# A change to a kernel

A Trainium2 kernel in raw Bass. Each change is traced through the code before it is run; then its result is given, and at the end why.

## The kernel

This version passes the check below. Parts that the changes do not touch are left out, as marked.

~~~python
from contextlib import ExitStack
import concourse.bass as bass
# ... lines 3 to 8 stand in the diff
AX = mybir.AxisListType
P = 128
B, N, C = 4, 2048, 256
H, DH = 16, 16
HALF = DH // 2
G = B * H
# ... lines 15 to 17 left out
FH = FF // 2
BLK = 16
CT = C // P
CHUNK = 512
CHUNKS = N // CHUNK
NCH = B * CHUNKS
KT = N // P
# ... lines 25 to 33 stand in the diff
BELOW = 1.0 + 2.0 ** -22
# ... lines 35 to 50 stand in the diff
    def __init__(self, eng, i):
        self.eng, self.i, self.products = eng, i, {}
    def __mul__(self, k):
        if k not in self.products:
            self.products[k] = self.eng.snap(self.i * k)
        return self.products[k]
class At:
    def __init__(self, i, c):
        self.i, self.c, self.u = i, c, c % UNROLL
    def times(self, k, plus=0):
        return self.i * (UNROLL * k) + (self.c * k + plus)
    def back(self, steps):
        return At(self.i, self.c - steps)
    def static(self, c):
        return isinstance(self.i, int) and self.c == c
    def quad(self, k, plus=0):
        return self.i * k + (self.c // UNROLL * k + plus)
# ... lines 68 to 73 stand in the diff
    last = total // UNROLL * UNROLL
    def straight(s):
        for lag, fn in stages:
            if 0 <= s - lag < total:
                fn(At(0, s - lag))
    if last - first < UNROLL:
        first = last = total + longest
    for s in range(first):
        straight(s)
    if last > first:
        with eng.Fori(0, (last - first) // UNROLL) as register:
            i = Turn(eng, register)
            for u in range(UNROLL):
                for lag, fn in stages:
                    fn(At(i, first + u - lag))
# ... lines 89 to 102 stand in the diff
    if alone:
        return (n.back(-8), slice(4, 8)) if isinstance(n.i, int) and n.c >= TILES - 8 else None
    return n, slice(0, 8 if n.c >= 8 else 4)
def each_head(eng, first, fn):
    turns = (G - first) // UNROLL
    for g in range(first):
# ... lines 109 to 113 left out
    for g in range(first + turns * UNROLL, G):
        fn(At(0, g))
def layer_kernel(nc, x, xT, sinT, cosT, w_qk, w_v, b_qk, b_v, w_proj, b_proj, w_gate, w_up, w_down, eye, out):
    nc.disable_value_cache = True
    ctx = ExitStack()
    with ctx:
        def sb(name, shape, dt=F32):
# ... lines 121 to 127 stand in the diff
        ps = ctx.enter_context(nc.psum_tensor("ps", [P, 8, 512], F32))
        ident = sb("ident", [P, P])
        ident16 = sb("ident16", [P, P], BF16)
        v_all = sb("v_all", [P, B * H * KT * DH])
        wgT = sb("wgT", [P, CT, FF])
        wuT = sb("wuT", [P, CT, FF])
# ... lines 134 to 144 stand in the diff
            def take(words, pattern=None, dt=F32, **dims):
                a = arena[:, at[0]:at[0] + words]
                at[0] += words
                assert at[0] <= arena_words
                if dt != F32:
                    a = a.bitcast(dt)
# ... lines 151 to 167 stand in the diff
            w_nat.append(v_all[:, w_at:w_at + words])
            w_at += words
            for small in (w_am, w_sc, w_inv):
                small.append(v_all[:, w_at:w_at + words // BLK])
# ... lines 172 to 186 stand in the diff
        sum_t = [take(KT) for _ in range(4)]
        at_r = [take(CT * P, "p (c t) -> p c t", c=CT) for _ in range(4)]
        sm_r = [take(CT * P, "p (c t) -> p c t", c=CT) for _ in range(4)]
        xr_r = [take(C) for _ in range(4)]
        y_r = [take(C) for _ in range(4)]
        x1_r = [take(C) for _ in range(4)]
# ... lines 193 to 199 left out
        std, rstd, shift, ln_t, ln_d, sums, var = (take(8) for _ in range(7))
        x_am, x_sc, x_inv = ([take(C // BLK) for _ in range(2)] for _ in range(3))
        h_am, h_sc, h_inv = ([take(FF // BLK) for _ in range(2)] for _ in range(3))
        hh_r = [v_all[:, i * FF:(i + 1) * FF] for i in range(4)]
        hm_r = [v_all[:, (4 + i) * FF:(5 + i) * FF] for i in range(2)]
        e_r = [v_all[:, (6 + i) * FF:(7 + i) * FF] for i in range(2)]
# ... lines 206 to 212 stand in the diff
        o_store = [sem(f"o_store{i}") for i in range(2)]
        inv_out = [sem(f"inv_out{i}") for i in range(4)]
        out_st = [sem(f"out_st{i}") for i in range(4)]
        w_pad, filled, w_step, w_quant, prep = (sem(n) for n in ("w_pad", "filled", "w_step", "w_quant", "prep"))
# ... lines 217 to 224 stand in the diff
        att_n, xb_done, proj_psum, y_done, y_step = (sem(n) for n in (
            "att_n", "xb_done", "proj_psum", "y_done", "y_step"))
        var_step, std_done, ln_step, x1_done = (sem(n) for n in ("var_step", "std_done", "ln_step", "x1_done"))
        xq_step, xr_step, xh_done, xhT_psum, xhT_out = (sem(n) for n in ("xq_step", "xr_step", "xh_done", "xhT_psum", "xhT_out"))
        gu_psum, e_done, h_done = (sem(n) for n in ("gu_psum", "e_done", "h_done"))
        hq_step, hr_step, hq_done, hT_psum, hT_out, dn_psum = (sem(n) for n in (
            "hq_step", "hr_step", "hq_done", "hT_psum", "hT_out", "dn_psum"))
        y2_done, y2_step, o_done = (sem(n) for n in ("y2_done", "y2_step", "o_done"))
# ... lines 233 to 237 left out
        def _(sp):
            def load_rows(dst, src, loaded):
                sp.dma_start(dst[:, 0:5, :], src[0:5 * P, :].rearrange("(r p) c -> p r c", p=P)).then_inc(loaded, 16)
                sp.dma_start(dst[0:LEFT, 5, :], src[5 * P:FF, :]).then_inc(loaded, 16)
            def load_x(n):
                wait_after(sp, v_psum, n.times(2, -2))
                sp.dma_start(xt[n.u % 2], xT.rearrange("(c p) t -> p c t", p=P)[:, :, bass.ds(n.times(CHUNK), CHUNK)]
                             ).then_inc(xt_in[n.u % 2], 16)
            sp.dma_start(wqk, w_qk.rearrange("(c p) n -> p c n", p=P)).then_inc(wa_in, 16)
            load_x(At(0, 0))
            load_rows(wg_n, w_gate, wffn_in[0])
            sp.dma_start(wv, w_v.rearrange("(c p) n -> p c n", p=P)).then_inc(wa_in, 16)
            sp.dma_start(bqk, b_qk).then_inc(wa_in, 16)
            for tab, src in ((cos_t, cosT), (sin_t, sinT)):
                for s in range(2):
                    sp.dma_start(tab[64 * s:64 * s + 64, PRE:N],
                                 src[HALF * s:HALF * s + HALF, :].unsqueeze(0).broadcast_to([8, HALF, ROPE])
                                 ).then_inc(tab_in, 16)
            load_x(At(0, 1))
            sp.dma_start(ident[:, :], eye).then_inc(ident_in, 16)
            load_rows(wu_n, w_up, wffn_in[1])
            sp.dma_start(wd_n, w_down.rearrange("(r p) f -> p r f", p=P)).then_inc(wffn_in[2], 16)
# ... lines 260 to 278 stand in the diff
            def load_first_stack(n):
# ... lines 280 to 293 stand in the diff
                        sp.dma_start(att_dram[g1, :, qb * CHUNK:(qb + 1) * CHUNK],
                                     ost[(c - 1) % 2][32 * qb:32 * qb + DH + 1, :]).then_inc(o_store[(c - 1) % 2], 16)
                if 2 <= g <= G + 1:
                    if g >= 6:
                        sp.wait_ge(inv_out[(c - 2) % 4], bm * 32 + 16 * ((c - 6) // 4 + 1))
                    sp.wait_ge(o_store[c % 2], bm * (64 * CHUNKS) + 16 * CHUNKS * ((c - 2) // 2 + 2))
                    sp.dma_start(sum_t[(c - 2) % 4], att_dram[g2, DH, :].rearrange("(p t) -> p t", p=P)
                                 ).then_inc(sum_in[(c - 2) % 4], 16)
                if g >= 3:
# ... lines 303 to 313 stand in the diff
                for c in range(8):
                    head(bm, c)
            for c in range(8):
                head(G // 8 - 1, c)
            att_v = att_dram.rearrange("(b g) r t -> b g r t", b=B)
            inv_v = inv_dram.rearrange("(b g) t -> b g t", b=B)
            def load_tile(b, q, c):
                if not isinstance(q, int):
                    sp.wait_ge(y_done, b * KT + q * 4 + (c - 3))
                for ct in range(CT):
                    heads, tokens = slice(ct * 8, ct * 8 + 8), bass.ds(q * (4 * P) + c * P, P)
                    sp.dma_start(at_r[c][:, ct], att_v[b, heads, 0:DH, tokens]).then_inc(c_in[c], 16)
                    sp.dma_start(sm_r[c][:, ct], inv_v[b, heads, tokens].unsqueeze(1).broadcast_to([8, DH, P])
                                 ).then_inc(c_in[c], 16)
                sp.dma_start(xr_r[c], x[bass.ds(b * N + q * (4 * P) + c * P, P), :]).then_inc(c_in[c], 16)
# ... lines 329 to 332 left out
            for p in range(2):
                sp.wait_ge(o_store[p], 16 * CHUNKS * (G // 2 + 1))
            for p in range(4):
                sp.wait_ge(inv_out[p], 16 * G // 4)
# ... lines 337 to 344 left out
        def _(pe):
            def transpose_weights(w):
# ... lines 347 to 352 left out
                for k, (a, r) in enumerate(groups):
                    n = 4 * w + k
                    wait_after(pe, wt_out, n - 1)
                    if w < 2:
                        for j in range(*r):
                            rows = min(P, FF - j * P)
                            mm = nc.tensor.transpose(ps[:, 6 + n % 2, (j - r[0]) * P:(j - r[0]) * P + rows],
                                                     (wg_n, wu_n)[w][0:rows, j, a * P:a * P + P], ident[0:rows, 0:rows])
                    else:
                        for j, (f0, nf) in enumerate(FK):
                            mm = nc.tensor.transpose(ps[0:nf, 6 + n % 2, j * P:j * P + P],
                                                     wd_n[:, r, a * FH + f0:a * FH + f0 + nf], ident[:, :])
                    mm.then_inc(wt_psum, 1)
            def weights(n):
# ... lines 367 to 369 left out
                if n.static(W_STEPS[2]):
# ... lines 371 to 373 left out
                    for c in range(CT):
                        mm = nc.tensor.matmul(ps[:, 6, 0:C], bv_cols[:, c], wp[:, c], start=(c == 0), stop=(c == CT - 1))
                    mm.then_inc(bias_psum, 1)
            pe.wait_ge(wa_in, 48)
            def project(n):
                p = n.u % 2
                pe.wait_ge(xt_in[p], n.quad(32, 16 * (n.u // 2 + 1)))
                for m in range(4):
                    wait_after(pe, qk_out, n.times(4, m - 3))
                    for c in range(CT):
                        mm = nc.tensor.matmul(ps[:, m, :], wqk[:, c, m * P:(m + 1) * P], xt[p][:, c],
                                              start=(c == 0), stop=(c == CT - 1))
                    mm.then_inc(qk_psum, 1)
                for v in range(2):
                    wait_after(pe, v_out, n.times(2, v - 1))
                    for t in range(2):
                        for c in range(CT):
                            mm = nc.tensor.matmul(ps[:, 4 + v, t * C:(t + 1) * C],
# ... lines 392 to 438 stand in the diff
                    pe.wait_ge(v_staged, g.times(1, 1))
                    wait_after(pe, o_out, g.times(1))
                pe.wait_ge(p_ready, g.times(TILES_S, CHUNKS * (kb + 1)))
                for qb in range(CHUNKS):
                    mm = nc.tensor.matmul(ps[32 * qb:32 * qb + 32, O_BANK, :], vs[g.u % 2][:, kb, :],
                                          pt[kb % 2][:, qb * CHUNK:(qb + 1) * CHUNK],
                                          start=(kb == 0), stop=(kb == KT - 1))
                mm.then_inc(pv_step, 1)
            def head(g):
                nxt, after = g.back(-1), g.back(-2)
                for kb in range(KT):
                    for qb in range(CHUNKS):
                        t_tile(g, kb, qb)
                        i = kb * CHUNKS + qb + AHEAD
                        if i < TILES_S and not g.static(G - 1):
# ... lines 454 to 480 stand in the diff
                for ct in range(CT):
                    mm = nc.tensor.matmul(ps[:, 0, 0:C], at_r[n.u][:, ct], wp[:, ct], start=(ct == 0), stop=(ct == CT - 1))
                mm.then_inc(proj_psum, 1)
            def xT_tile(n):
                pe.wait_ge(xh_done, n.times(1, 1))
                wait_after(pe, xhT_out, n.times(1))
                wait_after(pe, hT_out, n.times(2, -4))
                for ct in range(CT):
                    mm = nc.tensor.transpose(ps[:, 1, C + ct * P:C + (ct + 1) * P],
                                             xh_r[n.u][:, ct * P:(ct + 1) * P], ident[:, :])
                mm.then_inc(xhT_psum, 1)
            def hT_tile(n):
# ... lines 493 to 496 left out
                for bank, tiles in ((1, LESS), (6, FULL)):
                    for j, k in enumerate(tiles):
                        f0, nf = k // 3 * FH + FK[k % 3][0], FK[k % 3][1]
                        mm = nc.tensor.transpose(ps[0:nf, bank, j * P:(j + 1) * P], hh_r[n.u][:, f0:f0 + nf], ident[:, :])
                    mm.then_inc(hT_psum, 1)
            def gate_up(n):
                pe.wait_ge(xhT_out, n.times(1, 1))
                for hf in range(2):
                    wait_after(pe, h_done, n.times(2, hf - 1))
                    for ct in range(CT):
                        for w, bank in ((wgT, 2 + 2 * hf), (wuT, 3 + 2 * hf)):
                            mm = nc.tensor.matmul(ps[:, bank, 0:FH], xhT_r[n.u % 2][:, ct], w[:, ct, hf * FH:(hf + 1) * FH],
                                                  start=(ct == 0), stop=(ct == CT - 1))
                    mm.then_inc(gu_psum, 1)
            def down(n):
                wait_after(pe, y2_done, n.times(1))
                for j, k in enumerate(LESS + FULL):
# ... lines 514 to 516 left out
                    mm = nc.tensor.matmul(ps[:, 7, 0:C], hT_r[n.u % 2][0:nf, j], wdT[0:nf, k],
                                          start=(j == 0), stop=(j == 5))
                mm.then_inc(dn_psum, 1)
            run_steps(pe, TILES, [(7, xT_tile), (2, proj), (7, gate_up), (9, hT_tile), (9, down)])
        @block.scalar
        def _(act):
            def weights_out(step):
                for w in range(3):
                    if not step.static(W_STEPS[w]):
                        continue
                    for k in range(4):
# ... lines 528 to 533 left out
                        else:
# ... lines 535 to 537 left out
                            nc.scalar.activation(wdT[0:nf, 3 * hf + 2, r * P:(r + 1) * P], ps[0:nf, 6 + n % 2, 2 * P:3 * P],
                                                 ACT.Copy).then_inc(wt_out, 1)
            act.wait_ge(prep, 3)
            act.wait_ge(wa_in, 48)
            def v_out_of_psum(n):
                for v in range(2):
                    k0 = n.u * 4 + 2 * v
                    dst = v_all[:, bass.ds(n.quad(H * KT * DH), H * KT * DH)].rearrange("p (h t d) -> p t h d", h=H, t=KT)
                    nc.scalar.activation(dst[:, k0:k0 + 2], ps[:, 4 + v, :].rearrange("p (t h d) -> p t h d", t=2, h=H),
# ... lines 547 to 573 stand in the diff
                nc.scalar.activation(ost[g.u % 2], ps[:, O_BANK, :], ACT.Copy).then_inc(o_out, 1)
            def head(g):
                for kb in range(KT):
                    wait_after(act, pv_step, g.times(KT, kb - 1))
                    for qb in range(CHUNKS):
# ... lines 579 to 590 stand in the diff
            def norm1(n):
                act.wait_ge(ln_step, n.quad(LN_STEPS, LN_STEPS))
                wait_after(act, y2_done, n.times(1, -3))
                nc.scalar.activation(x1_r[n.u], y_r[n.u], ACT.Identity, bias=shift[:, n.u:n.u + 1],
                                     scale=rstd[:, n.u:n.u + 1]).then_inc(x1_done, 1)
            def norm2(n):
                act.wait_ge(ln_step, n.quad(LN_STEPS, 3 * LN_STEPS))
                wait_after(act, out_st[n.u], n.quad(16))
# ... lines 599 to 603 left out
            def xT_out(n):
                act.wait_ge(xhT_psum, n.times(1, 1))
                wait_after(act, gu_psum, n.times(2, -2))
                nc.scalar.activation(xhT_r[n.u % 2], ps[:, 1, C:2 * C].rearrange("p (c t) -> p c t", c=CT),
                                     ACT.Copy).then_inc(xhT_out, 1)
            def hT_out_of_psum(n):
# ... lines 610 to 612 left out
                nc.scalar.activation(hT_r[n.u % 2][0:nf, 0:2], ps[0:nf, 1, 0:2 * P].rearrange("p (k t) -> p k t", k=2),
                                     ACT.Copy).then_inc(hT_out, 1)
# ... lines 615 to 623 left out
            def deviation(n, alone):
                if group := norm_group(n, alone):
                    e, cols = group
                    act.wait_ge(var_step, e.quad(VAR_STEPS, VAR_STEPS))
# ... lines 628 to 634 left out
        def _(dve):
            def quantise(jobs):
# ... lines 637 to 643 left out
                for j, k in order:
                    for x, xn, m, am, sc, inv, step, at, blocks in jobs[j:j + 1]:
                        if k > 1:
                            dve.wait_ge(step, at({3: 1, 4: 2}.get(k, k - 1)))
# ... lines 648 to 672 left out
            nc.vector.tensor_scalar(bqk[:, 0:4:2], bqk[:, 0:4:2], SCALE, None, ALU.mult).then_inc(prep, 1)
            nc.vector.memset(cos_t[:, 0:PRE], 1.0).then_inc(prep, 1)
            nc.vector.memset(sin_t[:, 0:PRE], 0.0).then_inc(prep, 1)
            quantise_weights(0)
            dve.wait_ge(tab_in, 64)
            nc.vector.tensor_scalar(sin_t[0:64, PRE:N], sin_t[0:64, PRE:N], -1.0, None, ALU.mult).then_inc(prep, 1)
            dve.wait_ge(ident_in, 16)
            nc.vector.tensor_copy(ident16[:, :], ident[:, :]).then_inc(prep, 1)
            dve.wait_ge(wp_in, 48)
# ... lines 682 to 725 stand in the diff
                nc.vector.reciprocal(sum_t[g.u], sum_t[g.u]).then_inc(inverted, 1)
            each_head(dve, 3, maxima)
            for g in range(G - 3, G):
                invert_sums(At(0, g))
            dve.wait_ge(pv_step, G * KT)
            dve.wait_ge(o_out, G)
            def variance(n, alone):
# ... lines 733 to 736 left out
                at = lambda k: e.quad(VAR_STEPS, k)
# ... lines 738 to 740 left out
                if cols.stop == 8:
                    dve.wait_ge(y2_step, e.back(8).times(1, 1))
                nc.vector.tensor_tensor(g_d, g_bn[:, :, 1], g_bn[:, :, 4], ALU.subtract).then_inc(var_step, 1)
                nc.vector.tensor_tensor(g_var, g_bn[:, :, 2], g_bn[:, :, 5], ALU.add).then_inc(var_step, 1)
                nc.vector.tensor_tensor(g_sums, g_bn[:, :, 1], g_bn[:, :, 4], ALU.add).then_inc(var_step, 1)
                dve.wait_ge(var_step, at(1))
                nc.vector.tensor_tensor(g_d, g_d, g_d, ALU.mult).then_inc(var_step, 1)
                dve.wait_ge(var_step, at(2))
                nc.vector.tensor_scalar(g_var, g_var, 1.0 / C, EPS, ALU.mult, ALU.add).then_inc(var_step, 1)
                dve.wait_ge(var_step, at(5))
                nc.vector.scalar_tensor_tensor(out=g_var, in0=g_d, scalar=0.25, in1=g_var,
                                               op0=ALU.mult, op1=ALU.add).then_inc(var_step, 1)
            def inverse_std(n, alone):
# ... lines 754 to 758 left out
                def link(k, ins):
                    ins.then_inc(ln_step, 1)
                    dve.wait_ge(ln_step, e.quad(LN_STEPS, k))
                dve.wait_ge(std_done, e.quad(1, 1))
                if cols.start == 0:
                    wait_after(dve, x1_done, e.times(1, -3))
                if cols.stop == 8:
                    wait_after(dve, o_done, e.back(8).times(1, -3))
# ... lines 767 to 780 left out
            def residual2(n):
                dve.wait_ge(dn_psum, n.times(1, 1))
                wait_after(dve, o_done, n.times(1, -3))
                nc.vector.tensor_tensor(y2_r[n.u], ps[:, 7, 0:C], x1_r[n.u], ALU.add).then_inc(y2_done, 1)
# ... lines 785 to 814 left out
        def _(pool):
            nc.gpsimd.memset(wg_n[LEFT:P, 5, :], 0.0)
            nc.gpsimd.memset(wu_n[LEFT:P, 5, :], 0.0).then_inc(w_pad, 1)
            def round_weights(w):
                pool.wait_ge(w_step, 8 * w + 8)
                v, sc = w_nat[w].rearrange("p (b e) -> p b e", e=BLK), w_sc[w].unsqueeze(2)
                nc.gpsimd.tensor_tensor(w_nat[w], w_nat[w], w_m[:, 0:WIDTHS[w]], ALU.subtract).then_inc(w_quant, 1)
                pool.wait_ge(w_quant, 2 * w + 1)
                nc.gpsimd.tensor_tensor(v, v, sc.broadcast_to([P, WIDTHS[w] // BLK, BLK]), ALU.mult).then_inc(w_quant, 1)
            round_weights(0)
            pool.wait_ge(prep, 4)
            def times_sin(n):
                p = n.u % 2
# ... lines 828 to 847 stand in the diff
            for p in range(2):
                nc.gpsimd.memset(vs[p][:, :, DH + 1:], 0.0)
                mm = nc.gpsimd.memset(vs[p][:, :, DH:DH + 1], 1.0)
            mm.then_inc(b_const, 1)
            pool.wait_ge(v_out, 2 * NCH)
            pool.wait_ge(b_const, 2)
            def stage_v(g):
# ... lines 855 to 864 stand in the diff
                    pool.wait_ge(m_step, at(2))
                    nc.gpsimd.tensor_tensor(mp[p][:, q, 1], res[p][:, q], ones[:, :], ALU.mult).then_inc(m_step, 1)
                    pool.wait_ge(m_step, at(3))
                    nc.gpsimd.tensor_tensor(mp[p][:, q, 2], res[p][:, q], mp[p][:, q, 1], ALU.subtract).then_inc(m_split, 1)
                    if r == 0:
                        stage_v(g)
            each_head(pool, 1, split_maxima)
            pool.wait_ge(bias_done, 1)
            pool.wait_ge(pv_step, G * KT)
            def normalise(n):
                pool.wait_ge(c_in[n.u], n.quad(80, 80))
                nc.gpsimd.tensor_tensor(at_r[n.u], at_r[n.u], sm_r[n.u], ALU.mult).then_inc(att_n, 1)
                nc.gpsimd.tensor_tensor(xr_r[n.u], xr_r[n.u], bp_bc[:, :], ALU.add).then_inc(xb_done, 1)
            def rounded(t, m, sc, step, at, done, blocks):
                v = t.rearrange("p (b e) -> p b e", e=BLK)
                nc.gpsimd.tensor_tensor(t, t, m, ALU.subtract).then_inc(step, 1)
                pool.wait_ge(step, at)
                nc.gpsimd.tensor_tensor(v, v, sc.unsqueeze(2).broadcast_to([P, blocks, BLK]), ALU.mult).then_inc(done, 1)
# ... lines 883 to 926 left out
~~~

## The check

Each version is built for the chip and then run in the instruction-level simulator with its race detector on. The run must end, and the outputs must be finite and agree with the reference within bounds. A version can fail by a data race, a semaphore race, a deadlock, NaN or inf, wrong values, a read of memory that it has not written, or a refusal by the build. The simulator fills memory that was never written with NaN and refuses most reads of bytes that still belong to an earlier tile. The race detector takes semaphore waits and drains, with what follows from them, as order. Queue order serves between TensorE's matmuls and transposes, except in the row-tile case below; on another engine it does not order a compute instruction's write after an earlier compute instruction's read, whatever the distance. It also counts as data races, when nothing orders them, two engines on one PSUM bank and 32-partition quadrant, reads included; two matmuls from different row tiles of one tiling mode into one bank and quadrant; and two Pool instructions in which different Q7 cores both read or both write the same 16 partitions, the cores being counted from each operand's start partition. A wait on an engine's compute instruction covers its earlier compute instructions. Most reads of SBUF or PSUM bytes last written under another tensor's name are refused, padding included.

## Change 1, to the kernel above

~~~diff
--- before.py
+++ after.py
@@ -3,6 +3,7 @@
 from concourse import mybir
 F32 = mybir.dt.float32
 BF16 = mybir.dt.bfloat16
+F32R = mybir.dt.float32r
 I32 = mybir.dt.int32
 ALU = mybir.AluOpType
 ACT = mybir.ActivationFunctionType
@@ -25,9 +26,11 @@
 TILES = B * KT
 SCALE = 0.25
 EPS = 1e-5
-PARTS = 3
-STACK = 6 * DH
-ROWS = STACK + PARTS
+PARTS = 2
+STACK = 3 * DH
+MROWS = 3
+ROWS = MROWS + STACK
+SROW = 64
 UNROLL = 4
 FK = [(0, 128), (128, 128), (256, FH - 256)]
 FULL, LESS = (0, 1, 3, 4), (2, 5)
@@ -35,16 +38,18 @@
 ROUND = 1.5 * 2.0 ** 22
 EXPONENT = 0x7F800000
 TILES_S = KT * CHUNKS
+PAIRS = TILES_S // 2
 S_BANKS, T_BANKS, O_BANK = 4, 3, 7
 W_STEPS = (0, 3, 5)
-AHEAD = 4
+AHEAD = 16
+MGROUPS = 2
+M_AFTER = (26, 58)
 RING = []
 for _i in range(TILES_S):
-    RING.append(("s", _i, 0))
-    if _i == AHEAD - 1:
-        RING.append(("m", CHUNKS - 1, -1))
-    elif _i % 16 == AHEAD - 1:
-        RING.append(("m", _i // 16 - 1, 0))
+    RING.append(("t", _i))
+    if _i in M_AFTER:
+        RING.append(("m", M_AFTER.index(_i)))
+assert len(RING) % T_BANKS == 0
 VAR_STEPS = 6
 LN_STEPS = 6
 class Turn:
@@ -68,6 +73,11 @@
 def wait_after(eng, sem, value):
     if not isinstance(value, int) or value > 0:
         eng.wait_ge(sem, value)
+def run_straight(total, stages):
+    for s in range(total + max(lag for lag, _ in stages)):
+        for lag, fn in stages:
+            if 0 <= s - lag < total:
+                fn(At(0, s - lag))
 def run_steps(eng, total, stages):
     longest = max(lag for lag, _ in stages)
     first = -(-(longest + UNROLL) // UNROLL) * UNROLL
@@ -89,14 +99,9 @@
         for s in range(last, total + longest):
             straight(s)
 def ring_place(kind, i):
-    return next(q for q, (k, j, _) in enumerate(RING) if (k, j) == (kind, i))
-def t_bank(i):
-    return S_BANKS + (i % T_BANKS if i < TILES_S - 1 else 1)
-def before_in_bank(i):
-    d = 1
-    while t_bank((i - d) % TILES_S) != t_bank(i):
-        d += 1
-    return d
+    return RING.index((kind, i))
+def t_bank(q):
+    return S_BANKS + q % T_BANKS
 def norm_group(n, alone):
     if n.u != 3:
         return None
@@ -121,7 +126,7 @@
             return ctx.enter_context(nc.sbuf_tensor(name, shape, dt))
         def sem(name):
             return ctx.enter_context(nc.semaphore(name))
-        qk_dram = nc.dram_tensor("qk_parts", (B, 4, PARTS, 2, 8, HALF, N), BF16, kind="Internal").ap()
+        qk_dram = nc.dram_tensor("qk_parts", (B, 4, PARTS, 2, 8, HALF, N), F32, kind="Internal").ap()
         qk_heads = qk_dram.rearrange("b (m k) j s h d t -> (b m) k j s h d t", k=2)
         att_dram = nc.dram_tensor("att", (G, DH + 1, N), F32, kind="Internal").ap()
         inv_dram = nc.dram_tensor("inverse_sums", (G, N), F32, kind="Internal").ap()
@@ -134,11 +139,13 @@
         wdT = sb("wdT", [P, 6, C])
         wp = sb("wp", [P, CT, C])
         bp_bc = sb("bp_bc", [P, C])
-        ones = sb("ones", [P, 4])
+        ones = sb("ones", [P, 8])
         bv_t = sb("bv_t", [P, CT])[:, :]
         bv_cols = sb("bv_cols", [P, CT, P])
-        arena_words = 28440
+        arena_words = 22240
         arena = sb("arena", [P, arena_words])
+        qst = [sb(f"qst{i}", [SROW + STACK, N], F32R) for i in range(2)]
+        kst = [sb(f"kst{i}", [SROW + STACK, N], F32R) for i in range(2)]
         v_view = v_all[:, :].rearrange("p (b h t d) -> p b h t d", b=B, h=H, t=KT)
         def carve(start=0):
             at = [start]
@@ -151,17 +158,16 @@
                 return a.rearrange(pattern, **dims) if pattern else a
             return take
         take = carve()
-        q_f = [take(4 * CHUNK, "p (m t) -> p m t", m=4) for _ in range(2)]
+        qx = [take(4 * CHUNK, "p (m t) -> p m t", m=4) for _ in range(3)]
         rot = [take(4 * CHUNK, "p (m t) -> p m t", m=4) for _ in range(2)]
-        rop = [take(4 * CHUNK, "p (m t) -> p m t", m=4) for _ in range(2)]
-        part = [take(PARTS * 4 * CHUNK // 2, "p (j m t) -> p j m t", dt=BF16, j=PARTS, m=4) for _ in range(2)]
+        hi = [take(4 * CHUNK, "p (m t) -> p m t", m=4) for _ in range(2)]
         cos_t = take(N)
         sin_t = take(N)
         xt = [take(CT * CHUNK, "p (c t) -> p c t", c=CT) for _ in range(2)]
         wqk = take(CT * 2 * C, "p (c n) -> p c n", c=CT)
         wv = take(CT * C, "p (c n) -> p c n", c=CT)
         bqk = take(4)
-        phase_a_end = arena_words - (N + 2 * (KT * CHUNKS + 4 * KT))
+        phase_a_end = arena_words - 2 * (2 * KT + 4 * KT)
         WIDTHS = (6 * C, 6 * C, 2 * FF)
         w_nat, w_am, w_sc, w_inv, w_at = [], [], [], [], B * H * KT * DH // 2
         for words in WIDTHS:
@@ -172,15 +178,11 @@
                 w_at += words // BLK
         w_m = v_all[:, w_at:w_at + max(WIDTHS)]
         take = carve(phase_a_end)
-        qs, ks = [take(N // 2, dt=BF16)], [take(N // 2, dt=BF16)]
-        mx = [take(KT * CHUNKS, "p (q c) -> p q c", c=CHUNKS) for _ in range(2)]
+        mx = [take(KT * 2, "p (q c) -> p q c", c=2) for _ in range(2)]
         nm = [take(KT) for _ in range(2)]
         res = [take(KT) for _ in range(2)]
         mp = [take(KT * 2, "p (q j) -> p q j", dt=BF16, q=KT) for _ in range(2)]
         take = carve()
-        for _ in range(3):
-            qs.append(take(N // 2, dt=BF16))
-            ks.append(take(N // 2, dt=BF16))
         pt = [take(N) for _ in range(2)]
         vs = [take(KT * 32, "p (t d) -> p t d", t=KT) for _ in range(2)]
         ost = [take(CHUNK) for _ in range(2)]
@@ -206,7 +208,8 @@
         ident_in, wa_in, tab_in, wp_in = (sem(n) for n in ("ident_in", "wa_in", "tab_in", "wp_in"))
         wffn_in = [sem(f"wffn_in{i}") for i in range(3)]
         xt_in = [sem(f"xt_in{i}") for i in range(2)]
-        slot_in = [sem(f"slot_in{i}") for i in range(4)]
+        s_in = [sem(f"s_in{i}") for i in range(2)]
+        t_in = [sem(f"t_in{i}") for i in range(2)]
         sum_in = [sem(f"sum_in{i}") for i in range(4)]
         c_in = [sem(f"c_in{i}") for i in range(4)]
         parts_out = [sem(f"parts_out{i}") for i in range(2)]
@@ -217,8 +220,8 @@
         wt_psum, wt_out, b_const, bias_psum, bias_done = (sem(n) for n in (
             "wt_psum", "wt_out", "b_const", "bias_psum", "bias_done"))
         qk_psum, qk_out, v_psum, v_out = (sem(n) for n in ("qk_psum", "qk_out", "v_psum", "v_out"))
-        rot_ready, rotsin, t1_done, qr_done, p1_done, r1_done, p2_done, parts_ready = (sem(n) for n in (
-            "rot_ready", "rotsin", "t1_done", "qr_done", "p1_done", "r1_done", "p2_done", "parts_ready"))
+        rot_ready, rotsin, t1_done, qr_done, hi_done, parts_ready = (sem(n) for n in (
+            "rot_ready", "rotsin", "t1_done", "qr_done", "hi_done", "parts_ready"))
         s_psum, s_done, neg_max, m_step, m_split = (sem(n) for n in ("s_psum", "s_done", "neg_max", "m_step", "m_split"))
         mt_psum, mt_out, t_psum, p_ready = (sem(n) for n in ("mt_psum", "mt_out", "t_psum", "p_ready"))
         pv_step, v_staged, o_out, inverted = (sem(n) for n in ("pv_step", "v_staged", "o_out", "inverted"))
@@ -260,19 +263,22 @@
             sp.dma_start(wp[:, :, :], w_proj.rearrange("(c p) n -> p c n", p=P)).then_inc(wp_in, 16)
             sp.dma_start(bp_bc[:, :], b_proj.partition_broadcast(P)).then_inc(wp_in, 16)
             sp.dma_start(bv_t, b_v).then_inc(wp_in, 16)
-            def load_stack(bm, h8):
-                slot = h8 % 4
-                for i, j in enumerate((0, 0, 0, 1, 1, 2)):
-                    sp.dma_start(qs[slot][DH * i:DH * i + DH, :], qk_heads[bm, 0, j, :, h8]).then_inc(slot_in[slot], 16)
-                for i, n in ((0, 3), (3, 2), (5, 1)):
-                    sp.dma_start(ks[slot][DH * i:DH * i + DH * n, :], qk_heads[bm, 1, 0:n, :, h8]
-                                 ).then_inc(slot_in[slot], 16)
+            def load_rows_of(row, slot, bm, h8, loaded):
+                heads = qk_heads[bm]
+                q_rows, k_rows = (t[:, :].bitcast(F32) for t in (qst[slot], kst[slot]))
+                sp.dma_start(k_rows[row:row + DH, :], heads[1, 0, :, h8]).then_inc(loaded, 16)
+                sp.dma_start(k_rows[row + DH:row + 3 * DH, :], heads[1, 0:2, :, h8]).then_inc(loaded, 16)
+                sp.dma_start(q_rows[row:row + 2 * DH, :], heads[0, 0:2, :, h8]).then_inc(loaded, 16)
+                sp.dma_start(q_rows[row + 2 * DH:row + 3 * DH, :], heads[0, 0, :, h8]).then_inc(loaded, 16)
+            def load_s(bm, h8):
+                load_rows_of(SROW, h8 % 2, bm, h8, s_in[h8 % 2])
+            def load_t(bm, h8):
+                load_rows_of(MROWS, h8 % 2, bm, h8, t_in[h8 % 2])
             def store_parts(n):
                 sp.wait_ge(parts_ready, n.times(1, 1))
-                for j in range(PARTS):
-                    dst = qk_dram[n.quad(1)].rearrange("m j s h d t -> j (s h d) m t")
-                    sp.dma_start(dst[j, :, :, n.u * CHUNK:(n.u + 1) * CHUNK], part[n.u % 2][:, j]
-                                 ).then_inc(parts_out[n.u % 2], 16)
+                dst = qk_dram[n.quad(1)].rearrange("m j s h d t -> j (s h d) m t")
+                for j, part in enumerate((hi[n.c % 2], qx[n.c % 3])):
+                    sp.dma_start(dst[j, :, :, n.u * CHUNK:(n.u + 1) * CHUNK], part).then_inc(parts_out[n.c % 2], 16)
             def load_later_x(n):
                 if not n.static(0) and not n.static(1):
                     load_x(n)
@@ -280,14 +286,23 @@
                 if n.static(NCH - 3):
                     for p in range(2):
                         sp.wait_ge(parts_out[p], 16 * PARTS * CHUNKS // 2)
-                    load_stack(0, 0)
-            run_steps(sp, NCH, [(0, load_later_x), (3, store_parts), (3, load_first_stack)])
+                    load_s(0, 0)
+                    load_t(0, 0)
+                    load_s(0, 1)
+            run_straight(NCH, [(0, load_later_x), (3, store_parts), (3, load_first_stack)])
             for p in range(2):
                 sp.wait_ge(parts_out[p], 16 * PARTS * NCH // 2)
             def head(bm, c):
                 g = bm * 8 + c if isinstance(bm, int) else G // 2
-                g1, g2, g3, bm4 = (k if isinstance(bm, int) else sp.snap(k) for k in (
-                    bm * 8 + (c - 1), bm * 8 + (c - 2), bm * 8 + (c - 3), bm + (c + 4) // 8))
+                g1, g2, g3, bm_t, bm_s = (k if isinstance(bm, int) else sp.snap(k) for k in (
+                    bm * 8 + (c - 1), bm * 8 + (c - 2), bm * 8 + (c - 3), bm + (c + 1) // 8, bm + (c + 2) // 8))
+                if g < G - 1:
+                    if g >= 1:
+                        sp.wait_ge(t_psum, bm * (8 * TILES_S) + c * TILES_S)
+                    load_t(bm_t, (c + 1) % 8)
+                if g < G - 2:
+                    sp.wait_ge(s_psum, bm * (8 * PAIRS) + (c + 1) * PAIRS)
+                    load_s(bm_s, (c + 2) % 8)
                 if 1 <= g <= G:
                     sp.wait_ge(o_out, bm * 8 + c)
                     for qb in range(CHUNKS):
@@ -303,11 +318,6 @@
                     sp.wait_ge(inverted, bm * 8 + (c - 2))
                     sp.dma_start(inv_dram[g3].rearrange("(p t) -> p t", p=P), sum_t[(c - 3) % 4]
                                  ).then_inc(inv_out[(c - 3) % 4], 16)
-                if g < G - 4:
-                    sp.wait_ge(t_psum, bm * (8 * TILES_S) + (c + 1) * TILES_S)
-                    load_stack(bm4, (c + 4) % 8)
-            for h8 in range(1, 4):
-                load_stack(0, h8)
             for c in range(8):
                 head(0, c)
             with sp.Fori(1, G // 8 - 1) as bm:
@@ -392,47 +402,50 @@
                                                   xt[p][:, c, (2 * v + t) * P:(2 * v + t + 1) * P], wv[:, c],
                                                   start=(c == 0), stop=(c == CT - 1))
                     mm.then_inc(v_psum, 1)
-            run_steps(pe, NCH, [(0, project), (2, weights)])
+            run_straight(NCH, [(0, project), (2, weights)])
             pe.wait_ge(qk_out, 4 * NCH)
             pe.wait_ge(prep, 6)
-            def ring_free(g, q):
-                back = q - S_BANKS
-                if g.static(0) and back >= 0 and RING[back][2] < 0:
-                    back -= S_BANKS
-                if g.static(G):
-                    back -= S_BANKS
-                if g.static(0) and back < 0:
-                    return
-                kind, i, head_off = RING[back]
-                h = g.back((1 if back < 0 else 0) - head_off)
-                if kind == "s":
-                    pe.wait_ge(s_done, h.times(TILES_S, i + 1))
-                else:
-                    pe.wait_ge(mt_out, h.times(CHUNKS, i + 1))
             def s_tile(g, i):
+                pair = i // 2
                 if i == 0:
-                    pe.wait_ge(slot_in[g.u], g.quad(144, 144))
-                q = ring_place("s", i)
-                ring_free(g, q)
+                    pe.wait_ge(s_in[g.u % 2], g.quad(128, 64 * (g.u // 2 + 1)))
+                if i % 2 == 0 and not (g.static(0) and pair < 2):
+                    pe.wait_ge(s_done, g.times(PAIRS, pair - 1))
                 qt, kc = i // CHUNKS, i % CHUNKS
-                nc.tensor.matmul(ps[:, q % S_BANKS, :], qs[g.u][0:STACK, qt * P:(qt + 1) * P],
-                                 ks[g.u][0:STACK, kc * CHUNK:(kc + 1) * CHUNK],
-                                 start=True, stop=True).then_inc(s_psum, 1)
+                q, k = qst[g.u % 2], kst[g.u % 2]
+                mm = nc.tensor.matmul(ps[:, i % S_BANKS, :], q[SROW:SROW + STACK, qt * P:(qt + 1) * P],
+                                      k[SROW:SROW + STACK, kc * CHUNK:(kc + 1) * CHUNK], start=True, stop=True)
+                if i % 2:
+                    mm.then_inc(s_psum, 1)
+            def t_bank_free(g, q):
+                back = q - T_BANKS
+                if back >= 0 and RING[back][0] == "m" and g.static(G - 1):
+                    back -= T_BANKS
+                kind, i = RING[back]
+                h = g if back >= 0 else g.back(1)
+                if kind == "m":
+                    pe.wait_ge(mt_out, h.times(MGROUPS, MGROUPS + i + 1))
+                elif back >= 0 or not g.static(0):
+                    pe.wait_ge(p_ready, h.times(TILES_S, i + 1))
             def m_tile(g, r):
-                pe.wait_ge(m_split, g.times(CHUNKS, r + 1))
+                pe.wait_ge(m_split, g.times(MGROUPS, r + 1))
                 q = ring_place("m", r)
-                ring_free(g.back(RING[q][2]), q)
-                bank = ps[96:99, q % S_BANKS, :].bitcast(BF16)
-                for t in range(4):
-                    mm = nc.tensor.transpose(bank[:, t * P:(t + 1) * P], mp[g.u % 2][:, 4 * r + t, 0:PARTS], ident16[:, :])
+                if not g.static(0):
+                    t_bank_free(g.back(1), q)
+                bank = ps[0:MROWS, t_bank(q), :].bitcast(BF16)
+                for t in range(8):
+                    mm = nc.tensor.transpose(bank[:, t * P:(t + 1) * P], mp[g.u % 2][:, 8 * r + t, 0:MROWS], ident16[:, :])
                 mm.then_inc(mt_psum, 1)
             def t_tile(g, kb, qb):
                 i = kb * CHUNKS + qb
-                if kb == 0:
-                    pe.wait_ge(mt_out, g.times(CHUNKS, qb + 1))
-                wait_after(pe, p_ready, g.times(TILES_S, i - before_in_bank(i) + 1))
-                nc.tensor.matmul(ps[:, t_bank(i), :], ks[g.u][0:ROWS, kb * P:(kb + 1) * P],
-                                 qs[g.u][0:ROWS, qb * CHUNK:(qb + 1) * CHUNK],
+                if i == 0:
+                    pe.wait_ge(t_in[g.u % 2], g.quad(128, 64 * (g.u // 2 + 1)))
+                if i in (0, 2):
+                    pe.wait_ge(mt_out, g.times(MGROUPS, i // 2 + 1))
+                q = ring_place("t", i)
+                t_bank_free(g, q)
+                nc.tensor.matmul(ps[:, t_bank(q), :], kst[g.u % 2][0:ROWS, kb * P:(kb + 1) * P],
+                                 qst[g.u % 2][0:ROWS, qb * CHUNK:(qb + 1) * CHUNK],
                                  start=True, stop=True).then_inc(t_psum, 1)
             def pv(g, kb):
                 if kb == 0:
@@ -454,27 +467,27 @@
                             s_tile(nxt, i)
                         elif i >= TILES_S and not g.static(G - 1) and not g.static(G - 2):
                             s_tile(after, i - TILES_S)
-                    if kb % 4 == 3 and not g.static(G - 1):
-                        m_tile(nxt, kb // 4)
+                        if kb * CHUNKS + qb in M_AFTER and not g.static(G - 1):
+                            m_tile(nxt, M_AFTER.index(kb * CHUNKS + qb))
                     if kb:
                         pv(g, kb - 1)
                     elif not g.static(0):
                         pv(g.back(1), KT - 1)
-            for kind, i, head_off in RING:
-                if kind == "s":
-                    s_tile(At(0, 0), i)
-                elif not head_off:
-                    m_tile(At(0, 0), i)
+            for i in range(TILES_S):
+                s_tile(At(0, 0), i)
+                if i == TILES_S // 2 + 7:
+                    m_tile(At(0, 0), 0)
             for i in range(AHEAD):
                 s_tile(At(0, 1), i)
-            m_tile(At(0, 0), CHUNKS - 1)
+                if i == 7:
+                    m_tile(At(0, 0), 1)
             pe.wait_ge(b_const, 2)
             pe.wait_ge(v_out, 2 * NCH)
             pe.wait_ge(bias_done, 1)
             each_head(pe, 1, head)
             pv(At(0, G - 1), KT - 1)
             pe.wait_ge(o_out, G)
-            pe.wait_ge(s_done, G * TILES_S)
+            pe.wait_ge(s_done, G * PAIRS)
             def proj(n):
                 pe.wait_ge(att_n, n.times(1, 1))
                 wait_after(pe, y_done, n.times(1))
@@ -547,27 +560,27 @@
                                          ACT.Copy).then_inc(v_out, 1)
             def qk_out_of_psum(n):
                 p = n.u % 2
-                wait_after(act, t1_done, n.times(1, -1))
+                if n.c >= 3:
+                    act.wait_ge(parts_out[(n.c - 3) % 2], 16 * PARTS * ((n.c - 3) // 2 + 1))
                 for m in range(4):
                     act.wait_ge(qk_psum, n.times(4, m + 1))
-                    nc.scalar.activation(q_f[p][:, m], ps[:, m, :], ACT.Identity, bias=bqk[:, m:m + 1],
+                    nc.scalar.activation(qx[n.c % 3][:, m], ps[:, m, :], ACT.Identity, bias=bqk[:, m:m + 1],
                                          scale=1.0 if m % 2 else SCALE).then_inc(qk_out, 1)
                     if m == 0 and not n.static(0):
                         v_out_of_psum(n.back(1))
                 act.wait_ge(qk_out, n.times(4, 4))
                 wait_after(act, qr_done, n.times(1, -1))
                 for a, b in ((0, 64), (64, 0)):
-                    nc.scalar.activation(rot[p][a:a + 64], q_f[p][b:b + 64], ACT.Copy).then_inc(rot_ready, 1)
-            run_steps(act, NCH, [(0, qk_out_of_psum), (2, weights_out)])
+                    nc.scalar.activation(rot[p][a:a + 64], qx[n.c % 3][b:b + 64], ACT.Copy).then_inc(rot_ready, 1)
+            run_straight(NCH, [(0, qk_out_of_psum), (2, weights_out)])
             act.wait_ge(v_psum, 2 * NCH)
             v_out_of_psum(At(0, NCH - 1))
             act.sem_inc(o_store[0], 16 * CHUNKS)
             act.sem_inc(o_store[1], 16 * CHUNKS)
             def maxima(g, r):
-                bank = ring_place("m", r) % S_BANKS
-                act.wait_ge(mt_psum, g.times(CHUNKS, r + 1))
-                nc.scalar.activation(qs[g.u][96:99, r * CHUNK:(r + 1) * CHUNK],
-                                     ps[96:99, bank, :].bitcast(BF16)[:, 0:CHUNK], ACT.Copy).then_inc(mt_out, 1)
+                act.wait_ge(mt_psum, g.times(MGROUPS, r + 1))
+                nc.scalar.activation(qst[g.u % 2][0:MROWS, r * 2 * CHUNK:(r + 1) * 2 * CHUNK],
+                                     ps[0:MROWS, t_bank(ring_place("m", r)), :].bitcast(BF16), ACT.Copy).then_inc(mt_out, 1)
             def out_of_psum(g):
                 act.wait_ge(pv_step, g.times(KT, KT))
                 act.wait_ge(o_store[g.u % 2], g.quad(32 * CHUNKS, 16 * CHUNKS * (g.u // 2 + 1)))
@@ -579,12 +592,12 @@
                         i = kb * CHUNKS + qb
                         act.wait_ge(t_psum, g.times(TILES_S, i + 1))
                         nc.scalar.activation(pt[kb % 2][:, qb * CHUNK:(qb + 1) * CHUNK],
-                                             ps[:, t_bank(i), :], ACT.Exp).then_inc(p_ready, 1)
+                                             ps[:, t_bank(ring_place("t", i)), :], ACT.Exp).then_inc(p_ready, 1)
                         if not g.static(0) and kb == 1 and qb == 0:
                             out_of_psum(g.back(1))
-                    if kb % 4 == 3 and not g.static(G - 1):
-                        maxima(g.back(-1), kb // 4)
-            for r in range(CHUNKS):
+                        if i in M_AFTER and not g.static(G - 1):
+                            maxima(g.back(-1), M_AFTER.index(i))
+            for r in range(MGROUPS):
                 maxima(At(0, 0), r)
             each_head(act, 1, head)
             out_of_psum(At(0, G - 1))
@@ -682,44 +695,39 @@
             nc.vector.tensor_copy(bv_cols[:, :, :], bv_t.unsqueeze(2).broadcast_to([P, CT, P])).then_inc(prep, 1)
             dve.wait_ge(prep, 6)
             def times_cos(n):
-                p = n.u % 2
-                dve.wait_ge(qk_out, n.times(4, 4))
-                wait_after(dve, parts_ready, n.times(1, -1))
-                nc.vector.tensor_tensor(rop[p], q_f[p], cos_t[:, n.u * CHUNK:(n.u + 1) * CHUNK].unsqueeze(1)
+                x = qx[n.c % 3]
+                dve.wait_ge(rot_ready, n.times(2, 2))
+                nc.vector.tensor_tensor(x, x, cos_t[:, n.u * CHUNK:(n.u + 1) * CHUNK].unsqueeze(1)
                                         .broadcast_to([P, 4, CHUNK]), ALU.mult).then_inc(t1_done, 1)
-            def rope_and_first_part(n):
-                p = n.u % 2
+            def rope_and_high(n):
+                p, x = n.u % 2, qx[n.c % 3]
                 dve.wait_ge(rotsin, n.times(1, 1))
                 dve.wait_ge(t1_done, n.times(1, 1))
-                nc.vector.tensor_tensor(rop[p], rop[p], rot[p], ALU.add).then_inc(qr_done, 1)
+                nc.vector.tensor_tensor(x, x, rot[p], ALU.add).then_inc(qr_done, 1)
                 dve.wait_ge(qr_done, n.times(1, 1))
-                wait_after(dve, parts_out[p], n.quad(32 * PARTS, 16 * PARTS * (n.u // 2)))
-                nc.vector.tensor_copy(part[p][:, 0], rop[p]).then_inc(p1_done, 1)
-            def other_parts(n):
-                p = n.u % 2
-                dve.wait_ge(r1_done, n.times(1, 1))
-                nc.vector.tensor_copy(part[p][:, 1], rop[p]).then_inc(p2_done, 1)
-                dve.wait_ge(p2_done, n.times(1, 1))
-                nc.vector.tensor_tensor(part[p][:, 2], rop[p], part[p][:, 1], ALU.subtract).then_inc(parts_ready, 1)
+                if n.c >= 2:
+                    dve.wait_ge(parts_out[p], 16 * PARTS * (n.c // 2))
+                nc.vector.tensor_copy(hi[p].bitcast(F32R), x).then_inc(hi_done, 1)
             def later_weights(n):
                 for w in (1, 2):
                     if n.static(W_STEPS[w]):
                         quantise_weights(w)
-            run_steps(dve, NCH, [(1, rope_and_first_part), (2, other_parts), (0, times_cos), (0, later_weights)])
+            run_straight(NCH, [(1, rope_and_high), (0, times_cos), (0, later_weights)])
             dve.wait_ge(bias_psum, 1)
             nc.vector.tensor_tensor(bp_bc[:, :], ps[:, 6, 0:C], bp_bc[:, :], ALU.add).then_inc(bias_done, 1)
             def maxima(g):
-                for i in range(TILES_S):
-                    qt, kc = i // CHUNKS, i % CHUNKS
-                    dve.wait_ge(s_psum, g.times(TILES_S, i + 1))
-                    nc.vector.tensor_reduce(mx[g.u % 2][:, qt, kc:kc + 1], ps[:, ring_place("s", i) % S_BANKS, :], AX.X,
-                                            ALU.max).then_inc(s_done, 1)
+                for i in range(PAIRS):
+                    bank = 2 * i % S_BANKS
+                    dve.wait_ge(s_psum, g.times(PAIRS, i + 1))
+                    nc.vector.tensor_reduce(mx[g.u % 2][:, i // 2, i % 2:i % 2 + 1],
+                                            ps[:, bank:bank + 2, :].rearrange("p b t -> p (b t)"), AX.X, ALU.max
+                                            ).then_inc(s_done, 1)
                     if i % 16 == 15:
-                        dve.wait_ge(s_done, g.times(TILES_S, i + 1))
+                        dve.wait_ge(s_done, g.times(PAIRS, i + 1))
                         r = i // 16
-                        nc.vector.tensor_reduce(nm[g.u % 2][:, 4 * r:4 * r + 4], mx[g.u % 2][:, 4 * r:4 * r + 4], AX.X,
+                        nc.vector.tensor_reduce(nm[g.u % 2][:, 8 * r:8 * r + 8], mx[g.u % 2][:, 8 * r:8 * r + 8], AX.X,
                                                 ALU.max, negate=True).then_inc(neg_max, 1)
-                    if i == 47 and not (isinstance(g.i, int) and g.c < 3):
+                    if i == 23 and not (isinstance(g.i, int) and g.c < 3):
                         invert_sums(g.back(3))
             def invert_sums(g):
                 dve.wait_ge(sum_in[g.u], g.quad(16, 16))
@@ -828,20 +836,20 @@
                 pool.wait_ge(rot_ready, n.times(2, 2))
                 nc.gpsimd.tensor_tensor(rot[p], rot[p], sin_t[:, n.u * CHUNK:(n.u + 1) * CHUNK].unsqueeze(1)
                                         .broadcast_to([P, 4, CHUNK]), ALU.mult).then_inc(rotsin, 1)
-            def less_first_part(n):
-                p = n.u % 2
-                pool.wait_ge(p1_done, n.times(1, 1))
-                nc.gpsimd.tensor_tensor(rop[p], rop[p], part[p][:, 0], ALU.subtract).then_inc(r1_done, 1)
+            def low_part(n):
+                x = qx[n.c % 3]
+                pool.wait_ge(hi_done, n.times(1, 1))
+                nc.gpsimd.tensor_tensor(x, x, hi[n.u % 2], ALU.subtract).then_inc(parts_ready, 1)
             def later_weights(n):
                 for w in (1, 2):
                     if n.static(W_STEPS[w]):
                         round_weights(w)
-            run_steps(pool, NCH, [(0, times_sin), (1, less_first_part), (0, later_weights)])
+            run_straight(NCH, [(0, times_sin), (1, low_part), (0, later_weights)])
             pool.wait_ge(parts_ready, NCH)
             for p in range(2):
                 pool.wait_ge(parts_out[p], 16 * PARTS * NCH // 2)
-            for s in range(4):
-                mm = nc.gpsimd.memset(ks[s][96:99, :], 1.0)
+            for s in range(2):
+                mm = nc.gpsimd.memset(kst[s][0:MROWS, :].bitcast(F32), 1.0)
             mm.then_inc(b_const, 1)
             pool.wait_ge(b_const, 1)
             nc.gpsimd.memset(ones[:, :], 1.0)
@@ -855,10 +863,10 @@
                 nc.gpsimd.tensor_copy(vs[g.u % 2][:, :, 0:DH], v_all[:, bass.ds(g.times(KT * DH), KT * DH)]
                                       .rearrange("p (t d) -> p t d", t=KT)).then_inc(v_staged, 1)
             def split_maxima(g):
-                for r in range(CHUNKS):
-                    at = lambda k: g.times(3 * CHUNKS, 3 * r + k)
-                    p, q = g.u % 2, slice(4 * r, 4 * r + 4)
-                    pool.wait_ge(neg_max, g.times(CHUNKS, r + 1))
+                for r in range(MGROUPS):
+                    at = lambda k: g.times(3 * MGROUPS, 3 * r + k)
+                    p, q = g.u % 2, slice(8 * r, 8 * r + 8)
+                    pool.wait_ge(neg_max, g.times(MGROUPS, r + 1))
                     nc.gpsimd.tensor_tensor(mp[p][:, q, 0], nm[p][:, q], ones[:, :], ALU.mult).then_inc(m_step, 1)
                     pool.wait_ge(m_step, at(1))
                     nc.gpsimd.tensor_tensor(res[p][:, q], nm[p][:, q], mp[p][:, q, 0], ALU.subtract).then_inc(m_step, 1)
~~~

### Trace

1. Hunks in order.
   - F32R is added. PARTS becomes 2, STACK 48, ROWS 51, SROW 64, AHEAD 16, and RING is rebuilt for banks 4 to 6.
   - `run_straight`, `t_bank(q)` and F32 `qk_dram` come in. `ones` is 8 wide, `arena_words` is 22240, and `qst`/`kst` are new tensors.
   - The phase A carve gets `qx` x3, `rot` and `hi`. `mx` shrinks to two columns.
   - Semaphores `slot_in`, `p1_done`, `r1_done` and `p2_done` give way to `s_in`, `t_in` and `hi_done`.
   - SP gets `load_s`/`load_t`, new stores and new places in `head`.
   - PE gets new S, T and m tiles and a new prologue.
   - ACT, DVE and Pool follow: paired maxima, two m groups, and q/k split into high and low.

2. Space. Phase A takes 6144+4096+4096+2048+2048+2048+1024+512+4 = 22020 words. `phase_a_end` is 22240-192 = 22048. The second carve is 64+32+32+64 = 192 words and ends at 22240 exactly.
   FF is not printed. With 688 (the two-thirds width rounded to 16, which fits FK) the partition total is 512+256+65536+5504+5504+6144+2048+1024+32+8+1024+88960+32768 = 209320 B. The Trainium skill's SBUF page gives about 208 KiB usable, 212992 B. It fits.

3. Phase A buffers. Can ACT at n=3 overwrite `qx[0]` while store 0 reads it? It waits `parts_out[0]` >= 32, which is both DMAs of store 0. Could store 2 on the same semaphore fill that count? Store 2 needs `hi` of n=2, and DVE first waits `parts_out[0]` >= 32*(2//2) = 32. So the two stores are never in flight together. `times_cos` waits both `rot_ready` increments, so the ACT copies have read `qx`. `low_part` waits `hi_done`. All of this is ordered.

4. Stack loads. One load is four DMAs, 64 counts. Head 5 waits `quad(128, 64)` = 128+64 = 192, which is the third load of slot 1. `load_t(g+1)` waits `t_psum` >= 64g, so T tiles of g-1 are done. `load_s(g+2)` waits `s_psum` >= 32(g+1), so S tiles of g are done. The DMA sees `qst`/`kst` bitcast to F32, so no cast is asked of SP. The first loads need `parts_out` >= 64 on each parity, which is batch 0's four chunks. This holds.

5. Row products. k rows are k0,k0,k1 and q rows are q0,q1,q0: high·high, high·low and low·high. S uses partitions 64..111 and T uses 0..50. These are different row tiles, but S writes banks 0..3 and T banks 4..6, so they never share a bank. The `kst` rows 0..2 are memset before `b_const` 2, and PE waits for that before the first T tile.

6. Deadlock. In PE head g, S(g+2) tile 0 comes at T tile 48. SP head g issues that load before waiting on `o_out`. DVE pair 23 of S(g+1) needs the sums of head g-2, which SP loads in head g after `o_out` >= g. ACT gives that at kb 1 of head g, before T tile 31 where S tile 47 is issued. No cycle is found.

7. Ring positions. t0..t26 sit at q 0..26, m0 at 27, t27..t58 at 28..59, m1 at 60 and t59..t63 at 61..65. Length is 66 = 22*3. Steady state: t29 of head g is at q 30, back 27 is m0, and it waits `mt_out` >= 2g+3, the group for head g+1. m1 is at q 60, back 57 is t56, and it waits `p_ready`. For the last head, back moves to t24. These waits are right.

8. Which banks do the two m groups use? `t_bank(27)` = 4+0 = 4 and `t_bank(60)` = 4+0 = 4. Both use bank 4, partitions 0..2. In steady state the ring in between serves bank 4 many times with waits.
   The prologue is different: `m_tile(At(0, 0), 0)` after S tile 39, then `m_tile(At(0, 0), 1)` after tile 7 of head 1. The guard reads `if not g.static(0): t_bank_free(...)`, so both skip the bank wait.

9. Is the second write ordered after ACT's read of the first? ACT `maxima(At(0,0), 0)` waits `mt_psum` >= 1, reads bank 4 partitions 0..2 and posts `mt_out` 1. Between the two m tiles PE waits only on `s_done`, `s_in` and `m_split` >= 2.
   - `s_done` comes from DVE, which waits `s_psum`. `invert_sums` is skipped for c < 3.
   - `m_split` 2 comes from Pool, which waits `neg_max` >= 2 and `m_step`. Neither depends on `mt_out`. `stage_v` between the groups adds only a copy.
   - `s_in` comes from SP loads issued in phase A.

   No path leads from ACT's read to PE's second transpose. A TensorE write and a ScalarE read of bank 4, quadrant 0 are therefore unordered.

10. Does a later line meet a like gap? T tile 0 of head 0 is at q 0, also bank 4. It waits `mt_out` >= 1 for i == 0. `t_bank_free` has back -3, kind t, `g.static(0)`, so it waits for nothing. `mt_out` 2, ACT's read of the second group, is awaited only at i == 2. T tile 0 may thus overwrite bank 4 while or before ACT reads group 1. The waits on `b_const`, `v_out` and `bias_done` between them concern earlier work. This is a second unordered pair.

11. Is m_tile 0's own write to bank 4 ordered after the last `v_out_of_psum` read of that bank? `m_split` 1 follows Pool's `v_out` >= 2*NCH, so it is. `vs` rewriting in `stage_v(g)` follows `neg_max` of g, hence S tile 31 of g, issued at kb 3 of head g-1 after the last pv of g-2. This is ordered too.

12. Overlay of phase B. `pt` and `vs` lie over `qx`. Pool waits all `parts_out` before `b_const`, and PE waits `b_const` 2 before the first T tile, so ACT's first `pt` write follows. Ordered.

13. Weighing. The loads, phase A and steady ring hold on paper. The start of head 0 has two PE writes to bank 4 with no wait on ACT's reads there. The missing order exists on every schedule, and the Trainium skill's PSUM page calls same-bank, same-quadrant access by two engines a collision. Wrong maxima could follow, but the race detector would meet the unordered pair first. The forecast is a data race in the prologue, at the second m group or at T tile 0.

Verdict before the run: it fails with a data race (chance of passing: 6 in 100).

### Result

The version failed with a data race.

~~~text
PsumBankConflict: PSUM bank conflict (core 0): PE WRITE(ps) and the earlier Activation READ(ps) both use PSUM bank 4, partitions 0-31, and nothing orders them: the earlier instruction is Activation instruction #145 and engine PE is only synchronized with Activation instructions through #144.
Prior Instruction I-8389 : ACT Activation wait:S[mt_psum]>=1 out=[dt.float32r@qst0_set:[[2048, 3], [1, 1024]]] in=[dt.bfloat16@ps_set+4096:[[8192, 3], [1, 1024]], 0, 1, 0] func=ActivationFunctionType.Copy  update:S[mt_out]++1
Current Instruction I-2660 :  PE Matmult wait:S[m_split]>=2 out=[dt.bfloat16@ps_set+4096:[[8192, 3], [1, 128]]] in=[dt.bfloat16@ident16_set:[[128, 128], [1, 128]], dt.bfloat16@arena_set+44384:[[44480, 128], [1, 3]]] start_tensor_calc=True stop_tensor_calc=True is_transpose=True tile_size=(128, 32) tile_position=(0, 0) 
~~~

## Trying a fix

Steps 8 and 9 found it: the Matmult waiting `m_split` >= 2 is the second prologue group, and Activation #145 is ACT's first-group read of bank 4, partitions 0-31, with PE synchronized only through #144. The same slip at T tile 0, in step 10, needs mending too.

~~~diff
--- before.py
+++ after.py
@@ -433,4 +433,6 @@
                 if not g.static(0):
                     t_bank_free(g.back(1), q)
+                elif r:
+                    pe.wait_ge(mt_out, r)
                 bank = ps[0:MROWS, t_bank(q), :].bitcast(BF16)
                 for t in range(8):
@@ -442,5 +444,5 @@
                     pe.wait_ge(t_in[g.u % 2], g.quad(128, 64 * (g.u // 2 + 1)))
                 if i in (0, 2):
-                    pe.wait_ge(mt_out, g.times(MGROUPS, i // 2 + 1))
+                    pe.wait_ge(mt_out, g.times(MGROUPS, MGROUPS if g.static(0) else i // 2 + 1))
                 q = ring_place("t", i)
                 t_bank_free(g, q)
~~~

`mt_out` >= 1 puts the second group after ACT's first read of bank 4, and `mt_out` >= 2 puts T tile 0 after the second. ACT posts both after transposes already issued, so neither wait closes a cycle, and no count changes. The steady ring keeps its waits. The remaining risk is a fault hidden behind this early stop: the accuracy of the two-part float32r products, or an order resting on left-out lines. Chance of passing: 75 in 100.

The patched version passed the check.

The run confirms that the patched version passes, though it was not run on a chip. The patch cures the fault: both waits are on ACT's reads, and each stands before a reuse of bank 4. It gives up only the unordered overlap with those reads, and the change stays whole. No run tested either hunk alone, so that the T tile 0 wait is needed rests on step 10.

## Why change 1 failed

The deciding rule is in the message and in the Trainium skill's PSUM page: two engines on one bank and quadrant must be kept apart. Before the change, `m_tile` called `ring_free` for head 0 too, the groups shared banks 0 to 3 with the S tiles, and T tiles had banks of their own. On a chip an overlap raises an error and corrupts the read. The S tiles and reductions between the accesses may keep them apart in time. Whether they do is not run.

The trace in hindsight. The forecast was right. Steps 8 and 9 decided it, and they hold.

The recounts of steps 2, 4 and 7 hold as well: 22020 and 22048 words, 192 for head 5, ring length 66 and `mt_out` >= 2g+3. Step 2's partition total rests on a guessed `FF` of 688.

Step 10's second pair, T tile 0 against ACT's read of the second group, is named by no message. The patched version does not have it, since it waits `mt_out` >= 2 first. Its pass also settles the doubts on space, loads, accuracy and deadlock for the checker.

To carry over. When a rebuilt PSUM ring reuses a bank, compute the bank of each prologue use and find the wait, direct or through another engine, that puts it after the last reader, especially where a `static(0)` guard skips the usual bank wait.
